# A change to a kernel

A Trainium2 kernel in Tile. Each change is traced through the code before it is run; then its result is given, and at the end why.

## The reference

~~~python
import numpy as np
import jax
import jax.numpy as jnp
def _softmax(x, axis=-1):
    return jax.nn.softmax(x, axis=axis)
def _gelu(x):
    return jax.nn.gelu(x, approximate=True)
def _silu(x):
    return jax.nn.silu(x)
def _sigmoid(x):
    return jax.nn.sigmoid(x)
def _layernorm(x, axis=-1, eps=1e-05):
    m = jnp.mean(x, axis=axis, keepdims=True)
    v = jnp.var(x, axis=axis, keepdims=True)
    return (x - m) / jnp.sqrt(v + eps)
def _scatter_add(tgt, idx, src, axis=0):
    return tgt.at[idx].add(src)
def _segment_sum(src, seg, n):
    return jax.ops.segment_sum(src, seg, n)
kernel_name = 'mk_seq_preln_d1_jaxref_r4_021d00'
def setup_inputs(seed: int=0):
    np.random.seed(seed)
    _w = jnp.asarray
    def _L0_attn_setup():
        import jax, jax.numpy as jnp
        import numpy as np
        B, L, D, H = (2, 512, 256, 16)
        C = D // H
        SCALE = 1.0 / np.sqrt(D).astype(np.float32)
        key = jax.random.key(seed)
        ks = jax.random.split(key, 5)
        return {'x': jax.random.normal(ks[0], (B, L, D), dtype=jnp.float32), 'w_qkv': jax.random.normal(ks[1], (3 * D, D), dtype=jnp.float32) * (1.0 / np.sqrt(D)), 'b_qkv': jax.random.normal(ks[2], (3 * D,), dtype=jnp.float32) * 0.02, 'w_o': jax.random.normal(ks[3], (D, D), dtype=jnp.float32) * (1.0 / np.sqrt(D)), 'b_o': jax.random.normal(ks[4], (D,), dtype=jnp.float32) * 0.02}
    _L0_attn_in = _L0_attn_setup()
    def _L0_ffn_setup():
        import jax, jax.numpy as jnp
        import numpy as np
        E = 8
        G = 4
        LG = 2
        TOPK = 2
        ROUTE_SCALE = 1.0
        def _grouped_mm(x, w, counts):
            counts = counts.astype(jnp.int32)
            if hasattr(jax.lax, 'ragged_dot'):
                return jax.lax.ragged_dot(x, w, counts)
            offs = jnp.cumsum(counts)
            eid = jnp.searchsorted(offs, jnp.arange(x.shape[0]), side='right')
            oh = jax.nn.one_hot(eid, w.shape[0], dtype=x.dtype)
            return jnp.einsum('nd,ne,edh->nh', x, oh, w)
        key = jax.random.key(seed)
        ks = jax.random.split(key, 8)
        bs, slen, dim, hid, shid = (2, 512, 256, 128, 256)
        std = 0.02
        return {'x': jax.random.normal(ks[0], (bs, slen, dim), jnp.float32), 'w_gate': jax.random.normal(ks[1], (E, dim), jnp.float32) * std, 'w1': jax.random.normal(ks[2], (E, dim, hid), jnp.float32) * std, 'w2': jax.random.normal(ks[3], (E, hid, dim), jnp.float32) * std, 'w3': jax.random.normal(ks[4], (E, dim, hid), jnp.float32) * std, 'sw1': jax.random.normal(ks[5], (shid, dim), jnp.float32) * std, 'sw2': jax.random.normal(ks[6], (dim, shid), jnp.float32) * std, 'sw3': jax.random.normal(ks[7], (shid, dim), jnp.float32) * std, 'expert_bias': jnp.zeros((E,), jnp.float32)}
    _L0_ffn_in = _L0_ffn_setup()
    _d = {'L0_attn_x': _L0_attn_in['x'], 'L0_attn_w_qkv': _L0_attn_in['w_qkv'], 'L0_attn_b_qkv': _L0_attn_in['b_qkv'], 'L0_attn_w_o': _L0_attn_in['w_o'], 'L0_attn_b_o': _L0_attn_in['b_o'], 'L0_ffn_w_gate': _L0_ffn_in['w_gate'], 'L0_ffn_w1': _L0_ffn_in['w1'], 'L0_ffn_w2': _L0_ffn_in['w2'], 'L0_ffn_w3': _L0_ffn_in['w3'], 'L0_ffn_sw1': _L0_ffn_in['sw1'], 'L0_ffn_sw2': _L0_ffn_in['sw2'], 'L0_ffn_sw3': _L0_ffn_in['sw3'], 'L0_ffn_expert_bias': _L0_ffn_in['expert_bias']}
    _x0 = _d['L0_attn_x']
    _d['L0_attn_x'] = jax.random.normal(jax.random.fold_in(jax.random.key(seed), 1), (4, 2048, 256), dtype=_x0.dtype)
    del _x0
    return _d
def reference(L0_attn_x, L0_attn_w_qkv, L0_attn_b_qkv, L0_attn_w_o, L0_attn_b_o, L0_ffn_w_gate, L0_ffn_w1, L0_ffn_w2, L0_ffn_w3, L0_ffn_sw1, L0_ffn_sw2, L0_ffn_sw3, L0_ffn_expert_bias):
    def _L0_attn_ref(x, w_qkv, b_qkv, w_o, b_o):
        import jax, jax.numpy as jnp
        import numpy as np
        B, L, D, H = (2, 512, 256, 16)
        C = D // H
        SCALE = 1.0 / np.sqrt(D).astype(np.float32)
        b, l, d = x.shape
        h, c = (H, d // H)
        qkv = jnp.einsum('bld,ed->ble', x, w_qkv) + b_qkv
        q, k, v = jnp.split(qkv, 3, axis=-1)
        q = q.reshape(b, l, h, c)
        k = k.reshape(b, l, h, c)
        v = v.reshape(b, l, h, c)
        attn = jax.nn.softmax(jnp.einsum('blhc,bmhc->bhlm', q, k) * SCALE, axis=-1)
        heads = jnp.einsum('bhlm,bmhc->blhc', attn, v).reshape(b, l, d)
        return jnp.einsum('bld,ed->ble', heads, w_o) + b_o + x
    def _L0_ffn_ref(x, w_gate, w1, w2, w3, sw1, sw2, sw3, expert_bias):
        import jax, jax.numpy as jnp
        import numpy as np
        E = 8
        G = 4
        LG = 2
        TOPK = 2
        ROUTE_SCALE = 1.0
        def _grouped_mm(x, w, counts):
            counts = counts.astype(jnp.int32)
            if hasattr(jax.lax, 'ragged_dot'):
                return jax.lax.ragged_dot(x, w, counts)
            offs = jnp.cumsum(counts)
            eid = jnp.searchsorted(offs, jnp.arange(x.shape[0]), side='right')
            oh = jax.nn.one_hot(eid, w.shape[0], dtype=x.dtype)
            return jnp.einsum('nd,ne,edh->nh', x, oh, w)
        bs, slen, dim = x.shape
        xf = x.reshape(-1, dim)
        N = xf.shape[0]
        logits = xf @ w_gate.T
        scores = jax.nn.softmax(logits.astype(jnp.float32), axis=-1)
        original = scores
        s = (scores + expert_bias).reshape(N, G, E // G)
        group_scores = jax.lax.top_k(s, 2)[0].sum(-1)
        top_groups = jax.lax.top_k(group_scores, LG)[1]
        keep = jnp.zeros((N, G), bool).at[jnp.arange(N)[:, None], top_groups].set(True)
        masked = jnp.where(keep[:, :, None], s, -jnp.inf).reshape(N, E)
        topk_idx = jax.lax.top_k(masked, TOPK)[1]
        weights = (jnp.take_along_axis(original, topk_idx, axis=1) * ROUTE_SCALE).astype(x.dtype)
        counts = jnp.bincount(topk_idx.reshape(-1), length=E)
        flat_idx = topk_idx.reshape(-1)
        routed_in = xf[flat_idx]
        routed_in = (routed_in.astype(jnp.float32) * weights.reshape(-1, 1)).astype(x.dtype)
        h = jax.nn.silu(_grouped_mm(routed_in, w1, counts)) * _grouped_mm(routed_in, w3, counts)
        routed_out = _grouped_mm(h, w2, counts)
        shared = jax.nn.silu(xf @ sw1.T) * (xf @ sw3.T) @ sw2.T
        out = shared.at[flat_idx].add(routed_out)
        return out.reshape(bs, slen, dim)
    x = L0_attn_x
    x = x + _L0_attn_ref(_layernorm(x, axis=-1), L0_attn_w_qkv, L0_attn_b_qkv, L0_attn_w_o, L0_attn_b_o)
    x = x + _L0_ffn_ref(_layernorm(x, axis=-1), L0_ffn_w_gate, L0_ffn_w1, L0_ffn_w2, L0_ffn_w3, L0_ffn_sw1, L0_ffn_sw2, L0_ffn_sw3, L0_ffn_expert_bias)
    return x
_drawn_inputs = setup_inputs
def setup_inputs(seed=0):
    import zlib
    import numpy as np
    out = dict(_drawn_inputs(seed))
    spreads = {'L0_ffn_expert_bias': (0.0, 0.8)}
    factors = {'L0_attn_w_qkv': 2.683,
     'L0_attn_b_qkv': 4.768,
     'L0_attn_b_o': 5.817,
     'L0_ffn_w_gate': 8.0,
     'L0_ffn_w1': 6.951,
     'L0_ffn_w2': 6.058,
     'L0_ffn_w3': 6.819,
     'L0_ffn_sw1': 6.758,
     'L0_ffn_sw2': 6.71,
     'L0_ffn_sw3': 6.699}
    for name, (base, spread) in spreads.items():
        noise = np.random.default_rng([zlib.crc32(name.encode()), seed]).standard_normal(out[name].shape)
        drawn = base * np.exp(spread * noise) if base else spread * noise
        out[name] = jnp.asarray(drawn.astype(out[name].dtype))
    for name, factor in factors.items():
        out[name] = (out[name] * factor).astype(out[name].dtype)
    return out
~~~

## The kernel

This version passes the check below.

~~~python
from contextlib import ExitStack
from collections import deque
import numpy as np
import concourse.bass as bass
import concourse.tile as tile
from concourse import mybir
F32 = mybir.dt.float32
F32R = mybir.dt.float32r
BF16 = mybir.dt.bfloat16
AF = mybir.ActivationFunctionType
ALU = mybir.AluOpType
AX = mybir.AxisListType
PSUM = bass.MemoryType.PSUM
DRAM = bass.MemoryType.DRAM
P = 128
D = 256
H = 16
C = 16
E = 8
HID = 128
QC = 512
TQ = QC // P
VW = 4 * (C + 1) + 15
EPS = 1e-5
SCALE = 1.0 / 16.0
BIG = 3e38
PACE = 0.55
CHAIN = 1
LWAIT = 1
PAT = ("S M1 X S M1 A M1 L X M1",)
def const_array(rows):
    cols, at, parts = {}, 0, []
    def put(name, a):
        nonlocal at
        a = np.broadcast_to(np.asarray(a, np.float32), (P, np.shape(a)[-1]))
        cols[name] = (at, at + a.shape[1])
        parts.append(a)
        at += a.shape[1]
    i = np.arange(P)
    put("ident", np.eye(P))
    put("ones", np.ones((P, P)))
    e = np.arange(E)
    put("tri8", (e[None, :] < e[:, None]).astype(np.float32).reshape(1, -1))
    g = np.arange(4)
    put("tri4", (g[None, :] < g[:, None]).astype(np.float32).reshape(1, -1))
    nt = rows // P
    put("rows", (2 * (np.arange(nt)[None, :, None] * P + i[:, None, None]) + np.arange(2)[None, None, :]).reshape(P, -1))
    return np.ascontiguousarray(np.concatenate(parts, 1)), cols
def pad_array(L):
    pad = np.zeros((32, L), np.float32)
    pad[15] = 1.0
    return pad
def body(tc, B, L, cols, x, wqkv, bqk, bv, wo, bo, wg, w1, w2, w3, sw1, sw2, sw3, ebias, cst, pad, out):
    nc = tc.nc
    V, S, G, T = nc.vector, nc.scalar, nc.gpsimd, nc.tensor
    nchunk = B * L // QC
    NT = B * L // P
    NK = L // P
    NKC = L // QC
    NPER = L // QC
    MXS = 2 * 4 * 2 * NKC // NK
    ctx = ExitStack()
    pool = lambda name, bufs=1, space=None: ctx.enter_context(
        tc.tile_pool(name=name, bufs=bufs, **({"space": space} if space else {})))
    cp = pool("const")
    sb = pool("sb")
    ps_st = pool("ps_st", 2, PSUM)
    ps_av = pool("ps_av", 1, PSUM)
    ps_m = pool("ps_m", 3, PSUM)
    dr = pool("dr", 1, DRAM)
    r2 = lambda a: a.rearrange("p a b -> p (a b)")
    def mtile(name):
        return ps_m.tile([P, 512], F32, tag="m", name=name)
    NOSYNC = mybir.DependencyInfo(mybir.DependencyClass.NoSync, mybir.DependencyReason.DATA)
    chain = [None]
    def core(ins):
        if CHAIN and chain[0] is not None:
            tc.add_manual_dep(ins.ins, chain[0], NOSYNC, reason="order")
        chain[0] = ins.ins.name
    def rows(t, c):
        return t[c * QC:(c + 1) * QC, :].rearrange("(t p) d -> p t d", p=P)
    def xtile(name):
        return sb.tile([P, TQ, D], F32, tag="x", name=name, bufs=3)
    def f4(name, dt=F32):
        return sb.tile([P, 2, QC], dt, tag="f4", name=name, bufs=3)
    def hl(name):
        return [sb.tile([P, 2, QC], F32R, tag="hl", name=f"{name}{q}", bufs=4) for q in "hl"]
    xin = {}
    def load_x(ch):
        xin[ch] = xtile(f"x_{ch}")
        nc.sync.dma_start(xin[ch], rows(x, ch))
    load_x(0)
    cs = cp.tile([P, cst.shape[1]], F32, tag="cs", name="cs")
    nc.scalar.dma_start(cs, cst)
    K = {n: cs[:, a:b] for n, (a, b) in cols.items()}
    ident = K["ident"]
    def weight(name, src, early=False):
        n = src.shape[1]
        tmp = sb.tile([P, 2, n], F32, tag="et" if early else "sth", name=f"wt_{name}", bufs=6 if early else 2)
        (nc.scalar if early else nc.sync).dma_start(tmp, src.rearrange("(t p) n -> p t n", p=P))
        h, l = [cp.tile([P, 2, n], F32R, tag=f"{name}{q}", name=f"{name}{q}") for q in "hl"]
        S.copy(r2(h), r2(tmp))
        V.tensor_tensor(r2(l), r2(tmp), r2(h).bitcast(F32), ALU.subtract)
        return h, l
    b_qk = cp.tile([P, 4], F32, tag="b_qk", name="b_qk")
    nc.scalar.dma_start(b_qk, bqk)
    w_k = weight("w_k", wqkv[:, 256:512], True)
    w_q = weight("w_q", wqkv[:, 0:256], True)
    w_v = weight("w_v", wqkv[:, 512:768], True)
    def small(name, src, shape):
        t = cp.tile(shape, F32, tag=name, name=name)
        nc.scalar.dma_start(t, src)
        return t
    def mm3(o, lhs, rhs, lsl, rsl):
        k = 0
        for t in range(2):
            for a, b in ((0, 0), (0, 1), (1, 0)):
                T.matmul(o, lhs[a][:, t, lsl], rhs[b][:, t, rsl], start=k == 0, stop=k == 5)
                k += 1
    kst = [cp.tile([P, L], F32R, tag=f"kst{i}", name=f"kst{i}") for i in range(4)]
    qst = [cp.tile([P, QC], F32R, tag=f"qst{i}", name=f"qst{i}") for i in range(6)]
    kd = [dr.tile([H, 64, L], F32, tag=f"kd{i}", name=f"kd{i}") for i in range(2)]
    qd = [dr.tile([H, 64, L], F32, tag=f"qd{i}", name=f"qd{i}") for i in range(2)]
    vd = [dr.tile([P, 4, NK, VW], F32, tag=f"vd{i}", name=f"vd{i}") for i in range(2)]
    ad = [dr.tile([H, 32, L], F32, tag=f"ad{i}", name=f"ad{i}") for i in range(2)]
    resd = dr.tile([B * L, D], F32, tag="resd", name="resd")
    nhalf = cp.tile([P, TQ], F32, tag="nhalf", name="nhalf")
    V.memset(nhalf, -0.5)
    def fill_rows(t, r0, h0, h1, tok=slice(0, L)):
        src = pad[r0:r0 + 16, tok]
        nc.sync.dma_start(t[h0:h1, 48:64, tok], src.unsqueeze(0).broadcast_to([h1 - h0, 16, src.shape[1]]))
    def layernorm(X, Y, name):
        st = sb.tile([P, TQ, 6], F32, tag="bnst", name=f"st_{name}", bufs=2)
        mv = sb.tile([P, TQ, 2], F32, tag="bnmv", name=f"mv_{name}", bufs=2)
        rs = sb.tile([P, 2, TQ], F32, tag="bnrs", name=f"rs_{name}", bufs=2)
        for i in range(TQ):
            V.bn_stats(st[:, i, :], X[:, i, :])
            V.bn_aggr(mv[:, i, :], st[:, i, :])
            yield
        V.tensor_scalar(rs[:, 0, :], mv[:, :, 1], EPS, None, ALU.add)
        G.tensor_tensor(rs[:, 0, :], rs[:, 0, :], nhalf, ALU.pow)
        yield
        V.scalar_tensor_tensor(rs[:, 1, :], mv[:, :, 0], -1.0, rs[:, 0, :], ALU.mult, ALU.mult)
        yield
        for i in range(TQ):
            S.activation(Y[:, i, :], X[:, i, :], AF.Identity, scale=rs[:, 0, i:i + 1], bias=rs[:, 1, i:i + 1])
            if i % 2:
                yield
    def to_channels(src, name, keep=None, alloc=None, fast=False):
        f = keep if keep is not None or fast else f4(f"f_{name}")
        h, l = hl(f"t_{name}")
        for c in range(2):
            pt = (alloc or mtile)(f"pt_{name}{c}")
            for i in range(TQ):
                T.transpose(pt[:, i * P:(i + 1) * P], src[:, i, c * P:(c + 1) * P], ident)
            if fast:
                S.copy(h[:, c, :], pt)
                V.tensor_tensor(l[:, c, :], pt, h[:, c, :].bitcast(F32), ALU.subtract)
                if keep is not None:
                    S.copy(f[:, c, :], pt)
            else:
                S.copy(f[:, c, :], pt)
                S.copy(h[:, c, :], f[:, c, :])
                G.tensor_tensor(l[:, c, :], f[:, c, :], h[:, c, :].bitcast(F32), ALU.subtract)
            yield
        return h, l
    mark = {}
    def wait(n):
        for _ in range(n):
            yield
    xTs = {}
    def qk_proj(b, c, m, alloc=None, fast=False):
        n = f"{b}_{c}_{m}"
        xT = xTs[b, c]
        w = w_k if m >= 2 else w_q
        tok = slice(c * QC, (c + 1) * QC)
        pp = (alloc or mtile)(f"pp_{n}")
        mm3(pp, w, xT, slice((m % 2) * P, (m % 2 + 1) * P), slice(0, QC))
        hi = sb.tile([P, QC], F32R, tag="hi", name=f"hi_{n}", bufs=2)
        lo = sb.tile([P, QC], F32R, tag="lo", name=f"lo_{n}", bufs=2)
        if fast:
            S.activation(hi, pp, AF.Identity, bias=b_qk[:, m:m + 1])
            V.scalar_tensor_tensor(lo, pp, b_qk[:, m:m + 1], hi.bitcast(F32), ALU.add, ALU.subtract)
        else:
            f = sb.tile([P, QC], F32, tag="qkf", name=f"qkf_{n}", bufs=2)
            S.activation(f, pp, AF.Identity, bias=b_qk[:, m:m + 1])
            S.copy(hi, f)
            mark["G"] = G.tensor_tensor(lo, f, hi.bitcast(F32), ALU.subtract).ins
        h0 = 8 * (m % 2)
        dst = (kd if m >= 2 else qd)[b % 2]
        for r, src in enumerate((hi, hi, lo) if m >= 2 else (hi, lo, hi)):
            nc.sync.dma_start(dst[h0:h0 + 8, 16 * r:16 * r + 16, tok], src.bitcast(F32))
    def v_proj(b, c, half, alloc=None):
        n = f"{b}_{c}_{half}"
        xT = xTs[b, c]
        pv = (alloc or mtile)(f"pv_{n}")
        for j in range(2):
            i = 2 * half + j
            mm3(pv[:, j * D:(j + 1) * D], xT, w_v, slice(i * P, (i + 1) * P), slice(0, D))
        vt = sb.tile([P, 4, 2, VW], F32, tag="vt", name=f"vt_{n}", bufs=2)
        G.memset(vt, 1.0)
        for j in range(2):
            S.copy(vt[:, :, j, 0:68].rearrange("p g (h c) -> p g h c", c=17)[:, :, :, 0:16],
                   pv[:, j * D:(j + 1) * D].rearrange("p (g h c) -> p g h c", g=4, c=16))
        k0 = c * TQ + 2 * half
        nc.sync.dma_start(vd[b % 2][:, :, k0:k0 + 2, :], vt)
    xls = {}
    def norm(b, c):
        n = f"{b}_{c}"
        xls[b, c] = sb.tile([P, TQ, D], F32, tag="xn", name=f"xl_{n}", bufs=2)
        yield from layernorm(xin[b * NPER + c], xls[b, c], f"a{n}")
    def turn(b, c, alloc=None, fast=False):
        xTs[b, c] = yield from to_channels(xls[b, c], f"x{b}_{c}", alloc=alloc, fast=fast)
    def residual(b, c):
        ch = b * NPER + c
        X, xl = xin.pop(ch), xls.pop((b, c))
        for i in range(TQ):
            G.tensor_tensor(X[:, i, :], X[:, i, :], xl[:, i, :], ALU.add)
            G.tensor_tensor(X[:, i, :], X[:, i, :], b_o, ALU.add)
            yield
        nc.sync.dma_start(rows(resd, ch), X)
    def qkv(b, c):
        load_x(b * NPER + c)
        yield
        yield from norm(b, c)
        yield from turn(b, c)
        yield
        for m in (2, 3, 0, 1):
            qk_proj(b, c, m)
            yield
        for half in range(2):
            v_proj(b, c, half)
            yield
        yield from residual(b, c)
        del xTs[b, c]
    oh = cp.tile([P, NT, 2, E], BF16, tag="oh", name="oh")
    wgt = cp.tile([P, NT, 2], F32, tag="wgt", name="wgt")
    def route(ch, x2T):
        n = f"{ch}"
        r = lambda nm, shape, dt=F32: sb.tile(shape, dt, tag="r_" + nm, name=f"{nm}_{n}", bufs=1)
        lgT = mtile(f"lgT_{n}")
        for t in range(2):
            for i in range(TQ):
                T.matmul(lgT[32 * i:32 * i + 32, 0:P], w_g[:, t, :], x2T[:, t, i * P:(i + 1) * P],
                         start=t == 0, stop=t == 1, tile_position=(0, 32 * i))
        lgs = r("lgs", [P, P])
        S.copy(lgs, lgT[:, 0:P])
        yield
        lg = mtile(f"lg_{n}")
        T.transpose(lg[:, 0:P], lgs, ident)
        l3 = lg[:, 0:P].rearrange("p (t e) -> p t e", e=32)[:, :, 0:E]
        b3 = lambda a, w=E: a.unsqueeze(2).broadcast_to([P, TQ, w])
        mx = r("mx", [P, TQ])
        V.tensor_reduce(mx, l3, AX.X, ALU.max)
        sc = r("sc", [P, TQ, E])
        V.tensor_tensor(sc, l3, b3(mx), ALU.subtract)
        S.activation(sc, sc, AF.Exp)
        yield
        sm = r("sm", [P, TQ])
        V.tensor_reduce(sm, sc, AX.X, ALU.add)
        V.reciprocal(sm, sm)
        V.tensor_tensor(sc, sc, b3(sm), ALU.mult)
        sel = r("sel", [P, TQ, E])
        V.tensor_tensor(sel, sc, e_b.unsqueeze(1).broadcast_to([P, TQ, E]), ALU.add)
        gs = r("gs", [P, TQ, 4])
        s4 = sel.rearrange("p t (g k) -> p t g k", k=2)
        V.tensor_tensor(gs, s4[:, :, :, 0], s4[:, :, :, 1], ALU.add)
        yield
        def rank(val, w, tri, nm):
            gt = r("gt" + nm, [P, TQ, w, w])
            eq = r("eq" + nm, [P, TQ, w, w])
            rk = r("rk" + nm, [P, TQ, w])
            a = val.unsqueeze(2).broadcast_to([P, TQ, w, w])
            o = val.unsqueeze(3).broadcast_to([P, TQ, w, w])
            V.tensor_tensor(gt, a, o, ALU.is_gt)
            V.tensor_tensor(eq, a, o, ALU.is_equal)
            V.tensor_tensor(eq, eq, tri.rearrange("p (a b) -> p a b", a=w).unsqueeze(1).broadcast_to([P, TQ, w, w]), ALU.mult)
            yield
            V.tensor_tensor(gt, gt, eq, ALU.add)
            V.tensor_reduce(rk, gt, AX.X, ALU.add)
            return rk
        rg = yield from rank(gs, 4, K["tri4"], "4")
        kp = r("kp", [P, TQ, 4])
        V.tensor_scalar(kp, rg, 1.5, None, ALU.is_lt)
        k8 = r("k8", [P, TQ, 4, 2])
        V.tensor_tensor(k8, s4, kp.unsqueeze(3).broadcast_to([P, TQ, 4, 2]), ALU.mult)
        kn = r("kn", [P, TQ, 4])
        V.tensor_scalar(kn, kp, -1.0, BIG, ALU.add, ALU.mult)
        V.tensor_tensor(k8, k8, kn.unsqueeze(3).broadcast_to([P, TQ, 4, 2]), ALU.add)
        yield
        rk = yield from rank(k8.rearrange("p t g k -> p t (g k)"), E, K["tri8"], "8")
        yield
        tsl = slice(ch * TQ, (ch + 1) * TQ)
        tm = r("tm", [P, TQ, 2, E])
        for j in range(2):
            V.tensor_scalar(oh[:, tsl, j, :], rk, float(j), None, ALU.is_equal)
        V.tensor_tensor(tm, oh[:, tsl], sc.unsqueeze(2).broadcast_to([P, TQ, 2, E]), ALU.mult)
        V.tensor_reduce(wgt[:, tsl, :], tm, AX.X, ALU.add)
        yield
    ah = cp.tile([P, 2, HID], F32R, tag="ah", name="ah")
    al = cp.tile([P, 2, HID], F32R, tag="al", name="al")
    abT = cp.tile([P, E, 8], F32, tag="abT", name="abT")
    acc8 = cp.tile([8, D], F32, tag="acc8", name="acc8")
    x8 = cp.tile([P, 2, 8], F32, tag="x8", name="x8")
    def tables():
        with tc.issue_after(mark["G"]):
            G.memset(ah.bitcast(F32), 0.0)
            G.memset(al.bitcast(F32), 0.0)
        aT = sb.tile([P, 2, E, 8], F32, tag="aT8", name="aT8", bufs=1)
        bT = sb.tile([P, E, 8], F32, tag="bT8", name="bT8", bufs=1)
        wes = {}
        def load(e):
            wes[e] = sb.tile([P, 2, 2, HID], F32, tag="sth", name=f"we_{e}", bufs=2)
            for q in range(2):
                nc.sync.dma_start(wes[e][:, q], (w1, w3)[q][e].rearrange("(t p) n -> p t n", p=P))
        load(0)
        for e in range(E):
            if e + 1 < E:
                load(e + 1)
            yield from wait(3)
            pa = mtile(f"ta{e}")
            for q in range(2):
                for t in range(2):
                    T.matmul(pa[:, 8 * q:8 * q + 8], wes[e][:, q, t, :], x8[:, t, :], start=t == 0, stop=t == 1)
            S.copy(aT[:, 0, e, :], pa[:, 0:8])
            S.copy(bT[:, e, :], pa[:, 8:16])
        yield
        G.tensor_copy(aT[:, 1], aT[:, 0])
        G.tensor_tensor(abT, bT, aT[:, 0], ALU.mult)
        yield from wait(2)
        pt = mtile("tb")
        T.transpose(pt[:, 0:P], aT.rearrange("p d e j -> p (d e j)"), ident)
        for d in range(2):
            r0 = 64 * d
            S.copy(ah[r0:r0 + 64, d, :], pt[r0:r0 + 64, 0:P])
            V.tensor_tensor(al[r0:r0 + 64, d, :], pt[r0:r0 + 64, 0:P], ah[r0:r0 + 64, d, :].bitcast(F32), ALU.subtract)
        yield
    def moe():
        r = lambda nm, shape, dt=F32: sb.tile(shape, dt, tag="m_" + nm, name=f"m_{nm}", bufs=1)
        big = lambda nm, shape: sb.tile(shape, F32, tag="x", name=f"m_{nm}", bufs=3)
        cs_ = r("cs", [P, E])
        V.tensor_reduce(cs_, oh.rearrange("p t s e -> p e (t s)"), AX.X, ALU.add)
        pc = mtile("m_pc")
        T.matmul(pc[:, 0:E], K["ones"], cs_, start=True, stop=True)
        st = r("st", [P, 2, E + 1])
        G.memset(st, 0.0)
        V.tensor_copy(st[:, 0, 1:E + 1], pc[:, 0:E])
        cur = 0
        for d in (1, 2, 4):
            o, c = st[:, 1 - cur], st[:, cur]
            V.tensor_copy(o[:, 0:d + 1], c[:, 0:d + 1])
            V.tensor_tensor(o[:, d + 1:], c[:, d + 1:], c[:, 1:E + 1 - d], ALU.add)
            cur = 1 - cur
        cum = st[:, cur]
        NR = 2 * NT
        of = oh.rearrange("p t s e -> p (t s) e")
        wf = wgt.rearrange("p t s -> p (t s)")
        wsq = r("wsq", [P, NR])
        G.tensor_tensor(wsq, wf, wf, ALU.mult)
        oj = big("oj", [P, NR, E])
        G.tensor_tensor(oj, of, wsq.unsqueeze(2).broadcast_to([P, NR, E]), ALU.mult)
        ge = sb.tile([P, NR, E + 1], F32, tag="vst", name="m_ge", bufs=2)
        V.tensor_tensor(ge, K["rows"].unsqueeze(2).broadcast_to([P, NR, E + 1]),
                        cum.unsqueeze(1).broadcast_to([P, NR, E + 1]), ALU.is_ge)
        oe = big("oe", [P, NR, E])
        V.tensor_tensor(oe, ge[:, :, 0:E], ge[:, :, 1:E + 1], ALU.subtract)
        w_2 = [sb.tile([P, 4, D], F32, tag="x1", name=f"m_w2{h}", bufs=2) for h in range(2)]
        for h in range(2):
            nc.sync.dma_start(w_2[h], w2[4 * h:4 * h + 4].rearrange("e p n -> p e n"))
        yield
        pg = ps_av.tile([P, QC], F32, tag="av", name="pg")
        GR = 8
        NG = NR // GR
        ows, oTs, ths = {}, {}, {}
        def pick(g):
            sl = slice(g * GR, (g + 1) * GR)
            ob = sb.tile([P, GR, E, 8], BF16, tag="vt", name=f"ob_{g}", bufs=2)
            ow = ows[g] = sb.tile([P, GR, E, 8], F32, tag=("qkf", "lo")[g % 2], name=f"ow_{g}", bufs=2)
            ee = oe[:, sl, :].unsqueeze(3).broadcast_to([P, GR, E, 8])
            V.tensor_tensor(ob, ee, of[:, sl, :].unsqueeze(2).broadcast_to([P, GR, E, 8]), ALU.mult)
            G.tensor_tensor(ow, ee, oj[:, sl, :].unsqueeze(2).broadcast_to([P, GR, E, 8]), ALU.mult)
            pt = mtile(f"mo_{g}")
            obf = ob.rearrange("p r e j -> p (r e j)")
            for q in range(GR // 2):
                T.matmul(pt[:, q * P:(q + 1) * P], obf[:, q * P:(q + 1) * P], identb, start=True, stop=True)
            oT = oTs[g] = sb.tile([P, GR // 2, P], F32R, tag="hi", name=f"oT_{g}", bufs=2)
            V.tensor_copy(r2(oT), pt)
        def hidden(g):
            oT = oTs.pop(g)
            pu = ps_st.tile([P, 2, QC], F32, tag="st", name=f"mu_{g}")
            for q in range(4):
                for h, a in enumerate((ah, al)):
                    T.matmul(pu[:, q // 2, (q % 2) * 256:(q % 2 + 1) * 256], oT[:, q, :], r2(a), start=h == 0, stop=h == 1)
            th = ths[g] = sb.tile([P, GR, HID], F32, tag="et", name=f"mth_{g}", bufs=6)
            r0 = g * GR
            for q in range(4):
                S.activation(th[:, q, :], pu[:, 0, q * HID:(q + 1) * HID], AF.Sigmoid, scale=wf[:, r0 + q:r0 + q + 1])
            V.tensor_tensor(th[:, 4:8, :], pu[:, 1, :].rearrange("p (q h) -> p q h", q=4),
                            wf[:, r0 + 4:r0 + 8].unsqueeze(2).broadcast_to([P, 4, HID]), ALU.mult)
            S.activation(r2(th[:, 4:8, :]), r2(th[:, 4:8, :]), AF.Sigmoid)
        def gather(g):
            th, ow = ths.pop(g), ows.pop(g)
            for q in range(GR):
                ri = g * GR + q
                T.matmul(pg[:, 0:64], th[:, q, :], ow[:, q].rearrange("p e j -> p (e j)"),
                         start=ri == 0, stop=ri == NR - 1)
        for g in range(NG + 2):
            if g < NG:
                pick(g)
            if 1 <= g <= NG:
                hidden(g - 1)
            if g >= 2:
                gather(g - 2)
            yield
        gb = r("gb", [P, E, 8])
        V.tensor_tensor(gb, pg[:, 0:64].rearrange("p (e j) -> p e j", e=E), abT, ALU.mult)
        pr = mtile("m_pr")
        for e in range(E):
            T.matmul(pr[0:8, 0:D], gb[:, e, :], w_2[e // 4][:, e % 4, :], start=e == 0, stop=e == E - 1)
        V.tensor_tensor(acc8, pr[0:8, 0:D], acc8, ALU.add)
        nc.sync.dma_start(out[0:8, :], acc8)
        yield
    def heads_in(b, c, nh, aT, ahl, eng, lag):
        n = f"{b}_{c}"
        w = H * QC // P
        s1 = sb.tile([P, w], F32, tag="s1", name=f"s1_{n}", bufs=1)[0:nh * QC // w, :]
        tok = slice(c * QC, (c + 1) * QC)
        nc.sync.dma_start(s1, ad[b % 2][0:nh, 16, tok].rearrange("h (a n) -> h a n", n=w))
        parts = [(t, min(P, 16 * nh - P * t)) for t in range(2) if 16 * nh > P * t]
        for t, np_ in parts:
            nc.sync.dma_start(aT[0:np_, t, :], ad[b % 2][8 * t:8 * t + np_ // 16, 0:16, tok])
        yield from wait(1 + lag)
        V.reciprocal(s1, s1)
        rd = dr.tile([H * QC], F32, tag="rd", name=f"rd_{n}", bufs=2)
        nc.sync.dma_start(rd[0:nh * QC].rearrange("(p n) -> p n", n=w), s1)
        rb = f4(f"rb_{n}")
        for t, np_ in parts:
            nc.sync.dma_start(rb[0:np_, t, :], rd[8 * t * QC:(8 * t + np_ // 16) * QC].rearrange("(h q) -> h q", q=QC)
                              .unsqueeze(1).broadcast_to([np_ // 16, 16, QC]))
        yield from wait(3 + lag)
        for t, np_ in parts:
            eng.tensor_tensor(aT[0:np_, t, :], aT[0:np_, t, :], rb[0:np_, t, :], ALU.mult)
            S.copy(ahl[0][0:np_, t, :], aT[0:np_, t, :])
            eng.tensor_tensor(ahl[1][0:np_, t, :], aT[0:np_, t, :], ahl[0][0:np_, t, :].bitcast(F32), ALU.subtract)
    def post_a(b, c, ahl=None):
        ch = b * NPER + c
        n = f"{b}_{c}"
        fast = ahl is not None
        R = xtile(f"res_{n}")
        nc.sync.dma_start(R, rows(resd, ch))
        if not fast:
            ahl = hl(f"at_{n}")
            yield from heads_in(b, c, H, f4(f"aT_{n}"), ahl, G, 3 if b == B - 1 else 0)
            yield from wait(2)
        x1 = sb.tile([P, TQ, D], F32, tag="x1", name=f"x1_{n}", bufs=2)
        for half in range(2):
            po = mtile(f"po_{n}_{half}")
            for j in range(2):
                i = 2 * half + j
                mm3(po[:, j * D:(j + 1) * D], ahl, W["w_o"], slice(i * P, (i + 1) * P), slice(0, D))
            V.tensor_tensor(r2(x1[:, 2 * half:2 * half + 2, :]), po, r2(R[:, 2 * half:2 * half + 2, :]), ALU.add)
            yield
        x2 = sb.tile([P, TQ, D], F32, tag="xn", name=f"x2_{n}", bufs=2)
        yield from layernorm(x1, x2, f"b{n}")
        x2T = f4(f"x2T_{n}")
        x2hl = yield from to_channels(x2, f"x2{n}", keep=x2T, fast=fast)
        return ch, n, x1, x2T, x2hl
    last = {}
    def post_first(b, c):
        n = f"{b}_{c}l"
        last["ahl"] = hl(f"at_{n}")
        yield from heads_in(b, c, H - 4, f4(f"aT_{n}"), last["ahl"], G, 3)
    def last_heads(ao):
        pt = mtile("lh0")
        for i in range(TQ):
            T.transpose(pt[:, i * P:(i + 1) * P], ao[:, i * P:(i + 1) * P], ident)
        p4 = pt.rearrange("p (t h w) -> p t h w", t=TQ, w=32)
        rc = sb.tile([P, TQ, 4], F32, tag="rc", name="rc", bufs=1)
        at = sb.tile([P, TQ, P], F32, tag="qkf", name="lh_at", bufs=2)
        G.memset(at, 0.0)
        V.reciprocal(rc, p4[:, :, :, 16])
        V.tensor_tensor(at[:, :, 64:].rearrange("p t (h c) -> p t h c", c=16), p4[:, :, :, 0:16],
                        rc.unsqueeze(3).broadcast_to([P, TQ, 4, 16]), ALU.mult)
        pt = mtile("lh1")
        for i in range(TQ):
            T.transpose(pt[:, i * P:(i + 1) * P], at[:, i, :], ident)
        h, l = last["ahl"]
        S.copy(h[64:, 1, :], pt[64:, :])
        V.tensor_tensor(l[64:, 1, :], pt[64:, :], h[64:, 1, :].bitcast(F32), ALU.subtract)
    def post_b(ch, n, x1, x2T, x2hl, rt, eng=G):
        hT = f4(f"hT_{n}")
        hhl = hl(f"hT_{n}")
        for m in range(2):
            pa = mtile(f"pa_{n}_{m}")
            mm3(pa, W["s_1"], x2hl, slice(m * P, (m + 1) * P), slice(0, QC))
            th = sb.tile([P, QC], F32, tag="sth", name=f"th_{n}_{m}", bufs=2)
            S.activation(th, pa, AF.Tanh, scale=0.5)
            if eng is G:
                yield
            V.scalar_tensor_tensor(th, th, 1.0, pa, ALU.add, ALU.mult)
            yield
            next(rt, None)
            yield
            pb = mtile(f"pb_{n}_{m}")
            mm3(pb, W["s_3"], x2hl, slice(m * P, (m + 1) * P), slice(0, QC))
            V.scalar_tensor_tensor(hT[:, m, :], pb, 0.5, th, ALU.mult, ALU.mult)
            S.copy(hhl[0][:, m, :], hT[:, m, :])
            eng.tensor_tensor(hhl[1][:, m, :], hT[:, m, :], hhl[0][:, m, :].bitcast(F32), ALU.subtract)
            yield
            next(rt, None)
            yield
        yield
        for half in range(2):
            pd = mtile(f"pd_{n}_{half}")
            for j in range(2):
                i = 2 * half + j
                mm3(pd[:, j * D:(j + 1) * D], hhl, W["s_2"], slice(i * P, (i + 1) * P), slice(0, D))
            xv = r2(x1[:, 2 * half:2 * half + 2, :])
            V.tensor_tensor(xv, pd, xv, ALU.add)
            yield
        if ch == 0:
            S.copy(acc8, x1[0:8, 0, :])
            nc.sync.dma_start(out[8:P, :], x1[8:P, 0, :])
            nc.sync.dma_start(out[P:QC, :].rearrange("(t p) d -> p t d", p=P), x1[:, 1:, :])
        else:
            nc.sync.dma_start(rows(out, ch), x1)
    def both(a, b):
        live = [a, b]
        while live:
            for g in list(live):
                try:
                    next(g)
                except StopIteration:
                    live.remove(g)
            yield
    def post(b, c):
        end = b * NPER + c == nchunk - 1
        p = yield from post_a(b, c, last.get("ahl") if end else None)
        ch, x2T = p[0], p[3]
        rt = route(ch, x2T)
        next(rt)
        if ch == 0:
            G.tensor_copy(x8, x2T[:, :, 0:8])
            if B == 1:
                queue.append(tables())
        if not end:
            yield
            yield from post_b(*p, rt)
            yield from rt
        else:
            for _ in rt:
                pass
            yield from both(moe(), post_b(*p, iter(()), V))
    queue = deque()
    def pump(k=1):
        while k > 0 and queue:
            try:
                next(queue[0])
                k -= 1
            except StopIteration:
                queue.popleft()
    def drain(gen=None):
        while queue and (gen is None or gen in queue):
            pump()
    units = [(b, g, c) for b in range(B - 1) for g in range(4) for c in range(NPER)]
    units += [(B - 1, g, c) for h in range(2) for g in range(4) for c in range(h * NPER // 2, (h + 1) * NPER // 2)]
    fresh = [u == 0 or units[u][:2] != units[u - 1][:2] for u in range(len(units))]
    kset = np.cumsum(fresh) - 1
    vst = {}
    def kq(u, p):
        return kst[2 * int(kset[u] % 2) + p], qst[2 * (u % 3) + p]
    def load_k(u, cols):
        b, g, c = units[u]
        for p in range(2):
            h = 4 * g + 2 * p
            nc.sync.dma_start(kq(u, p)[0][:, cols].bitcast(F32), kd[b % 2][h:h + 2, :, cols].rearrange("h r n -> (h r) n"))
    def load_unit(u, keys=True):
        b, g, c = units[u]
        for p in range(2):
            h = 4 * g + 2 * p
            nc.sync.dma_start(kq(u, p)[1].bitcast(F32),
                              qd[b % 2][h:h + 2, :, c * QC:(c + 1) * QC].rearrange("h r n -> (h r) n"))
        if keys and fresh[u]:
            load_k(u, slice(0, L))
    def load_v(u):
        b, g, c = units[u]
        if fresh[u]:
            vst[kset[u]] = sb.tile([P, NK, VW], F32, tag="vst", name=f"vst_{kset[u]}", bufs=2)
            mark["D"] = nc.sync.dma_start(vst[kset[u]], vd[b % 2][:, g]).ins
    later = deque()
    qz = []
    def mx_stream():
        for u in range(len(units)):
            ms = sb.tile([P, 4, TQ, NKC], F32, tag="ms", name=f"ms_{u}", bufs=2)
            for kc in range(NKC):
                for p in range(2):
                    kt_, qt_ = kq(u, p)
                    for qt in range(TQ):
                        for j in range(2):
                            pm = mtile(f"mx_{u}_{kc}{p}{qt}{j}")
                            r0 = 64 * j
                            keys = slice(kc * QC, (kc + 1) * QC)
                            if u == 0:
                                T.matmul(pm, qz[p][:, j, qt * P:(qt + 1) * P], kt_[:, keys], start=True, stop=True)
                            else:
                                core(T.matmul(pm, qt_[r0:r0 + 63, qt * P:(qt + 1) * P], kt_[r0:r0 + 63, keys],
                                              start=True, stop=True))
                            mark["V"] = V.tensor_reduce(ms[:, 2 * p + j, qt, kc:kc + 1], pm, AX.X, ALU.max).ins
                            if (p, qt, kc, j) == (1, TQ - 1, NKC - 1, 1):
                                finish_mx(u, ms)
                            yield
    def finish_mx(u, ms):
        mm = sb.tile([P, 4 * TQ], F32, tag="mm", name=f"mm_{u}", bufs=2)
        V.tensor_reduce(mm, ms.rearrange("p h q k -> p (h q) k"), AX.X, ALU.max)
        def tr():
            pt = mtile(f"mt_{u}")
            ins = T.transpose(pt[0:4 * TQ, 0:P], mm, ident).ins
            mr = sb.tile([4 * TQ, P], F32R, tag="mr", name=f"mr_{u}", bufs=2)
            S.activation(mr, pt[0:4 * TQ, 0:P], AF.Copy, scale=-1.0)
            for p in range(2):
                qt_ = kq(u, p)[1]
                for j in range(2):
                    r0, h = 64 * j + 63, 2 * p + j
                    nc.sync.dma_start(qt_[r0:r0 + 1, :].bitcast(F32).rearrange("o (a n) -> o a n", n=P),
                                      mr[TQ * h:TQ * h + TQ, :].bitcast(F32))
            return ins
        later.append((LWAIT, tr))
    def finish_unit(u, av):
        b, g, c = units[u]
        if u == len(units) - 1:
            ao = sb.tile([P, QC], F32, tag="ao", name=f"ao_{u}", bufs=2)
            S.copy(ao, av)
            last_heads(ao)
            return
        ao = sb.tile([P, QC], F32, tag="ao", name=f"ao_{u}", bufs=2)
        S.copy(ao, av)
        nc.sync.dma_start(ad[b % 2][4 * g:4 * g + 4, :, c * QC:(c + 1) * QC].rearrange("h r n -> (h r) n"), ao)
    pair = []
    def alloc(name):
        if not pair:
            t = ps_st.tile([P, 2, QC], F32, tag="st", name=name)
            pair.extend((t[:, 1, :], t[:, 0, :]))
        return pair.pop()
    def run(gen):
        for _ in gen:
            pass
    def front(c, alloc=alloc):
        run(turn(0, c, alloc, fast=c < 2))
        qk_proj(0, c, 2, alloc, fast=c == 0)
        load_k(0, slice(c * QC, (c + 1) * QC))
    def proj(c, *ms):
        for m in ms:
            qk_proj(0, c, m, alloc)
    def v_pair(c):
        for half in range(2):
            v_proj(0, c, half, alloc)
    def maxima(n):
        for _ in range(n):
            next(mxs)
    load_x(1)
    fill_rows(kd[0], 0, 0, 4)
    fill_rows(qd[0], 16, 0, 4, slice(0, QC))
    load_x(2)
    for i in range(2):
        qz.append(sb.tile([P, 2, QC], F32R, tag="et", name=f"qz{i}", bufs=6))
        V.memset(r2(qz[i]).bitcast(F32), 0.0)
    mxs = mx_stream()
    run(norm(0, 0))
    run(norm(0, 1))
    front(0, mtile)
    qk_proj(0, 0, 0, mtile, fast=True)
    load_unit(0, keys=False)
    for p in range(2):
        for j in range(2):
            r0 = 64 * j
            S.copy(qz[p][r0:r0 + 48, j, :], qst[p][r0:r0 + 48, :].bitcast(F32))
    b_o = small("b_o", bo.partition_broadcast(P), [P, D])
    bvc = small("bvc", bv, [P, 2])
    wob = sb.tile([P, 2, QC], F32, tag="et", name="wob", bufs=6)
    nc.scalar.dma_start(wob[:, :, 0:D], wo.rearrange("(t p) n -> p t n", p=P))
    G.tensor_copy(wob[:, :, D:D + P], bvc.unsqueeze(2).broadcast_to([P, 2, P]))
    pb0 = mtile("bo")
    for t in range(2):
        T.matmul(pb0[:, :D], wob[:, t, D:D + P], wob[:, t, 0:D], start=t == 0, stop=t == 1)
    V.tensor_tensor(b_o, pb0[:, :D], b_o, ALU.add)
    norm2 = norm(0, 2)
    for _ in range(5):
        next(norm2)
    front(1)
    run(residual(0, 0))
    load_x(3)
    run(norm2)
    proj(0, 3, 1)
    v_pair(0)
    maxima(16)
    front(2)
    proj(1, 0, 1)
    fill_rows(qd[0], 16, 0, 4, slice(QC, L))
    load_unit(1)
    proj(1, 3)
    v_pair(1)
    run(residual(0, 1))
    run(norm(0, 3))
    maxima(16)
    front(3)
    v_pair(2)
    run(residual(0, 2))
    maxima(16)
    v_pair(3)
    run(residual(0, 3))
    load_v(0)
    proj(2, 0, 1, 3)
    maxima(16)
    mt = later.popleft()[1]()
    with tc.issue_after(mt):
        proj(3, 0, 1, 3)
    for c in range(4):
        del xTs[0, c]
    def setup():
        yield
        for i in range(2):
            h = 0 if i else 4
            with tc.issue_after(mark["D"]):
                fill_rows(kd[i], 0, h, H)
                fill_rows(qd[i], 16, h, H)
            yield
        with tc.issue_after(mark["G"]):
            G.memset(w_g, 0.0)
            G.tensor_copy(identb, ident)
        nc.sync.dma_start(w_g[:, :, 0:E], wg.rearrange("(t p) n -> p t n", p=P))
        nc.sync.dma_start(e_b, ebias.partition_broadcast(P))
        for n, src in (("w_o", wo), ("s_1", sw1), ("s_3", sw3), ("s_2", sw2)):
            with tc.issue_after(mark["S"]), tc.issue_after(mark["V"]):
                W[n] = weight(n, src)
            yield
    W = {}
    w_g = cp.tile([P, 2, 32], F32, tag="w_g", name="w_g")
    e_b = cp.tile([P, E], F32, tag="e_b", name="e_b")
    identb = cp.tile([P, P], BF16, tag="identb", name="identb")
    LEAD = max(1, NK // 4)
    for _ in range(LEAD * MXS):
        next(mxs, None)
    chain[0] = None
    ready = []
    av = None
    def do_av():
        nonlocal av
        while ready:
            u, kt, es = ready.pop(0)
            if kt == 0:
                av = ps_av.tile([P, QC], F32, tag="av", name=f"av_{u}")
            b, g, c = units[u]
            for q in range(4):
                core(T.matmul(av[32 * q:32 * q + 32, :], vst[kset[u]][:, kt, 17 * q:17 * q + 32], es[q // 2][:, q % 2, :],
                              start=kt == 0, stop=kt == NK - 1, tile_position=(0, 32 * q)))
            if kt == NK - 1:
                finish_unit(u, av)
                if b == B - 1 and g == 3 and u < len(units) - 1:
                    queue.append(post(b, c))
                if u == len(units) - 2:
                    queue.append(post_first(B - 1, NPER - 1))
    nqkv = {}
    credit = [0.0]
    queue.append(setup())
    for u, (b, g, c) in enumerate(units):
        if u % 4 == 0:
            w = u % (4 * NPER) // 4
            if b + 1 < B and w < NPER:
                nqkv[b + 1] = qkv(b + 1, w)
                queue.append(nqkv[b + 1])
            if b and w < NPER:
                queue.append(post(b - 1, w))
            if B > 1 and b == B - 1 and w == 0:
                queue.append(tables())
        for kt in range(NK):
            es = []
            for op in PAT[kt % len(PAT)].split():
                if op == "S":
                    p = len(es)
                    kt_, qt_ = kq(u, p)
                    st = ps_st.tile([P, 2, QC], F32, tag="st", name=f"st_{u}_{kt}_{p}")
                    for j in range(2):
                        r0 = 64 * j
                        core(T.matmul(st[:, j, :], kt_[r0:r0 + 64, kt * P:(kt + 1) * P], qt_[r0:r0 + 64, :], start=True, stop=True))
                    et = sb.tile([P, 2, QC], F32, tag="et", name=f"et_{u}_{kt}_{p}", bufs=6)
                    mark["S"] = S.activation(et, st, AF.Exp, scale=SCALE).ins
                    es.append(et)
                elif op[0] == "M":
                    for _ in range(int(op[1:]) * MXS // 4):
                        next(mxs, None)
                elif op == "A":
                    do_av()
                elif op == "L":
                    for _ in range(len(later)):
                        left, run = later.popleft()
                        if left <= 0:
                            run()
                        else:
                            later.append((left - 1, run))
                elif op == "X":
                    credit[0] += 2.0 if u >= len(units) - 2 else PACE
                    while credit[0] >= 1:
                        credit[0] -= 1
                        pump(1)
            ready.append((u, kt, es))
            if kt == NK - LEAD - 1 and u + 2 < len(units):
                if units[u + 2][0] != units[u][0] and units[u + 2][0] in nqkv:
                    drain(nqkv[units[u + 2][0]])
                load_unit(u + 2)
            if kt == NK // 2 and u + 1 < len(units):
                load_v(u + 1)
    drain()
    do_av()
    while later:
        later.popleft()[1]()
    queue.append(post(B - 1, NPER - 1))
    drain()
    ctx.close()
def _layout(inputs, B, L):
    f = lambda n: np.ascontiguousarray(inputs[n])
    cst, cols = const_array(B * L)
    a = {
        "x": f("L0_attn_x").reshape(B * L, D),
        "wqkv": f("L0_attn_w_qkv").T,
        "bqk": f("L0_attn_b_qkv")[:512].reshape(4, P).T,
        "bv": f("L0_attn_b_qkv")[512:].reshape(2, P).T,
        "wo": f("L0_attn_w_o").T,
        "bo": f("L0_attn_b_o"),
        "wg": f("L0_ffn_w_gate").T,
        "w1": f("L0_ffn_w1"),
        "w2": f("L0_ffn_w2"),
        "w3": f("L0_ffn_w3"),
        "sw1": f("L0_ffn_sw1").T,
        "sw2": f("L0_ffn_sw2").T,
        "sw3": f("L0_ffn_sw3").T,
        "ebias": f("L0_ffn_expert_bias"),
        "cst": cst,
        "pad": pad_array(L),
    }
    return {k: np.ascontiguousarray(v) for k, v in a.items()}, cols
def kernel(**inputs):
    import concourse.bacc as bacc
    from concourse.bass_utils import run_bass_kernel_spmd
    inputs = {k: np.asarray(v) for k, v in inputs.items()}
    B, L, _ = inputs["L0_attn_x"].shape
    a, cols = _layout(inputs, B, L)
    nc = bacc.Bacc("TRN2", target_bir_lowering=False, num_devices=1)
    args = {n: nc.dram_tensor(n, v.shape, mybir.dt.from_np(v.dtype), kind="ExternalInput").ap() for n, v in a.items()}
    out = nc.dram_tensor("out", (B * L, D), F32, kind="ExternalOutput").ap()
    with tile.TileContext(nc) as tc:
        body(tc, B, L, cols, out=out, **args)
    r = run_bass_kernel_spmd(nc, [a], core_ids=[0])
    return r.results[0]["out"].reshape(B, L, D)
~~~

## The check

Each version is built for the chip and then run in the instruction-level simulator with its race detector on. The run must end, and the outputs must be finite and agree with the reference within bounds. A version can fail by a data race, a semaphore race, a deadlock, NaN or inf, wrong values, a read of memory that it has not written, or a refusal by the build. The simulator fills memory that was never written with NaN and refuses most reads of bytes that still belong to an earlier tile. Tile gives a tile its slot at its first write; tiles of one tag take their slots in the order in which the code first writes them, while other ready work may be reordered; a deadlock over slots is found when the kernel is built.

## Change 1, to the kernel above

~~~diff
--- before.py
+++ after.py
@@ -50,7 +50,7 @@
     pad = np.zeros((32, L), np.float32)
     pad[15] = 1.0
     return pad
-def body(tc, B, L, cols, x, wqkv, bqk, bv, wo, bo, wg, w1, w2, w3, sw1, sw2, sw3, ebias, cst, pad, out):
+def body(tc, B, L, cols, x, wqkv, bqk, bst, bv, wo, bo, wg, w1, w2, w3, sw1, sw2, sw3, ebias, cst, pad, out):
     nc = tc.nc
     V, S, G, T = nc.vector, nc.scalar, nc.gpsimd, nc.tensor
     nchunk = B * L // QC
@@ -106,6 +106,8 @@
     nc.scalar.dma_start(b_qk, bqk)
     w_k = weight("w_k", wqkv[:, 256:512], True)
     w_q = weight("w_q", wqkv[:, 0:256], True)
+    b_st = cp.tile([P, 6], F32, tag="b_st", name="b_st")
+    nc.scalar.dma_start(b_st, bst)
     w_v = weight("w_v", wqkv[:, 512:768], True)
     def small(name, src, shape):
         t = cp.tile(shape, F32, tag=name, name=name)
@@ -644,10 +646,27 @@
     def run(gen):
         for _ in gen:
             pass
+    def spread(w, name):
+        t = sb.tile([P, 2, 2, 4, 64], F32R, tag="et", name=name, bufs=6)
+        V.memset(t.rearrange("p q t h r -> p (q t h r)").bitcast(F32), 0.0)
+        for q in range(2):
+            for k in range(2):
+                S.copy(t[:, q, k, :, 0:48].rearrange("p h (r i) -> p h r i", i=16),
+                       w[q][:, k, 0:64].rearrange("p (h i) -> p h i", i=16).unsqueeze(2).broadcast_to([P, 4, 3, 16]))
+        return [t[:, q].rearrange("p t h r -> p t (h r)") for q in range(2)]
+    def stack(c, q, p, alloc, dst):
+        n = f"{q}{c}{p}"
+        ps = alloc(f"sk_{n}")
+        mm3(ps, first[q], xTs[0, c], slice(p * P, (p + 1) * P), slice(0, QC))
+        f = sb.tile([P, QC], F32, tag="qkf", name=f"sf_{n}", bufs=2)
+        hi = sb.tile([P, QC], F32R, tag="hi", name=f"sh_{n}", bufs=2)
+        S.activation(f, ps, AF.Identity, bias=b_st[:, 2 * q + p:2 * q + p + 1])
+        S.copy(hi, f)
+        V.scalar_tensor_tensor(dst, hi.bitcast(F32), b_st[:, 4 + q:5 + q], f, ALU.mult, ALU.add)
     def front(c, alloc=alloc):
         run(turn(0, c, alloc, fast=c < 2))
-        qk_proj(0, c, 2, alloc, fast=c == 0)
-        load_k(0, slice(c * QC, (c + 1) * QC))
+        for p in range(2):
+            stack(c, 0, p, alloc, kst[p][:, c * QC:(c + 1) * QC])
     def proj(c, *ms):
         for m in ms:
             qk_proj(0, c, m, alloc)
@@ -658,22 +677,20 @@
         for _ in range(n):
             next(mxs)
     load_x(1)
-    fill_rows(kd[0], 0, 0, 4)
-    fill_rows(qd[0], 16, 0, 4, slice(0, QC))
     load_x(2)
     for i in range(2):
         qz.append(sb.tile([P, 2, QC], F32R, tag="et", name=f"qz{i}", bufs=6))
-        V.memset(r2(qz[i]).bitcast(F32), 0.0)
+        G.memset(r2(qz[i]).bitcast(F32), 0.0)
     mxs = mx_stream()
+    first = [spread(w_k, "first_k"), spread(w_q, "first_q")]
     run(norm(0, 0))
     run(norm(0, 1))
     front(0, mtile)
-    qk_proj(0, 0, 0, mtile, fast=True)
-    load_unit(0, keys=False)
     for p in range(2):
+        stack(0, 1, p, alloc, qst[p])
         for j in range(2):
-            r0 = 64 * j
-            S.copy(qz[p][r0:r0 + 48, j, :], qst[p][r0:r0 + 48, :].bitcast(F32))
+            r = slice(64 * j, 64 * j + 64)
+            (G.tensor_copy if j else S.copy)(qz[p][r, j, :], qst[p][r, :].bitcast(F32))
     b_o = small("b_o", bo.partition_broadcast(P), [P, D])
     bvc = small("bvc", bv, [P, 2])
     wob = sb.tile([P, 2, QC], F32, tag="et", name="wob", bufs=6)
@@ -690,18 +707,18 @@
     run(residual(0, 0))
     load_x(3)
     run(norm2)
-    proj(0, 3, 1)
     v_pair(0)
     maxima(16)
+    proj(0, 0, 1, 2, 3)
     front(2)
-    proj(1, 0, 1)
-    fill_rows(qd[0], 16, 0, 4, slice(QC, L))
+    fill_rows(qd[0], 16, 0, 4)
+    proj(1, 0)
     load_unit(1)
-    proj(1, 3)
     v_pair(1)
     run(residual(0, 1))
     run(norm(0, 3))
     maxima(16)
+    proj(1, 1, 2, 3)
     front(3)
     v_pair(2)
     run(residual(0, 2))
@@ -709,13 +726,16 @@
     v_pair(3)
     run(residual(0, 3))
     load_v(0)
-    proj(2, 0, 1, 3)
     maxima(16)
     mt = later.popleft()[1]()
     with tc.issue_after(mt):
-        proj(3, 0, 1, 3)
-    for c in range(4):
-        del xTs[0, c]
+        proj(2, 0, 2)
+    def rest():
+        for c, m in ((3, 0), (3, 2), (2, 1), (3, 1), (2, 3), (3, 3)):
+            qk_proj(0, c, m)
+            yield
+        for c in range(4):
+            del xTs[0, c]
     def setup():
         yield
         for i in range(2):
@@ -761,6 +781,7 @@
                     queue.append(post_first(B - 1, NPER - 1))
     nqkv = {}
     credit = [0.0]
+    queue.append(rest())
     queue.append(setup())
     for u, (b, g, c) in enumerate(units):
         if u % 4 == 0:
@@ -816,6 +837,13 @@
     queue.append(post(B - 1, NPER - 1))
     drain()
     ctx.close()
+def stack_bias(b):
+    t = np.zeros((2, 2, 2, 4, 16), np.float32)
+    for q, b0 in enumerate((256, 0)):
+        t[q, :, :, 0:3] = b[b0:b0 + 64].reshape(2, 2, 1, 16)
+    t[0, :, :, 3, 15] = 1.0
+    r = np.arange(P) % 64 // 16
+    return np.concatenate([t.reshape(4, P).T] + [-(r == k)[:, None].astype(np.float32) for k in (2, 1)], 1)
 def _layout(inputs, B, L):
     f = lambda n: np.ascontiguousarray(inputs[n])
     cst, cols = const_array(B * L)
@@ -836,6 +864,7 @@
         "ebias": f("L0_ffn_expert_bias"),
         "cst": cst,
         "pad": pad_array(L),
+        "bst": stack_bias(f("L0_attn_b_qkv")),
     }
     return {k: np.ascontiguousarray(v) for k, v in a.items()}, cols
 def kernel(**inputs):
~~~

### Trace

1. The hunks in order.
 - `body` gains `bst`.
 - A [P, 6] constant `b_st` is loaded on the ACT queue.
 - New `spread` builds two tiles of tag "et". New `stack` uses one PSUM tile plus tags "qkf" and "hi" and writes a slice of `kst` or `qst`.
 - `front` writes `kst[p]` through `stack` in place of `qk_proj(0, c, 2)` and `load_k`.
 - `fill_rows(kd[0], 0, 0, 4)` and the early `qd[0]` fill go. The `qz` memset moves to GpSimd.
 - `qst[0..1]` come from `stack`, and the `qz` copies cover 64 rows, half of them on GpSimd.
 - The `proj` calls are reordered, and `fill_rows(qd[0], 16, 0, 4)` now covers all tokens.
 - A generator `rest` is queued ahead of `setup`.
 - `stack_bias` and the `bst` input are added.

2. Does `stack` give the rows that the DRAM route gave? For K the old rows per head were hi, hi, lo, then pad with row 63 equal to 1. `spread` copies each head's 16 columns to r = 0, 1, 2 and leaves columns 48 to 63 zero. `stack` forms `hi * b_st[4+q] + f`. For q = 0 the column is -1 where r == 2, so rows 0 to 31 store f rounded to F32R, rows 32 to 47 store f - hi, and row 63 stores 0 + bias 1. For q = 1 the column is -1 where r == 1: hi, lo, hi, with row 63 equal to 0. That matches `(hi, lo, hi)` and the zero half of `pad`. The layout holds.

3. Do the biases and shapes line up? `t.reshape(4, P).T` gives column 2q+p, with partitions (j, r, 16). `b[b0:b0+64].reshape(2, 2, 1, 16)` gives (p, j), and b0 is 256 for K and 0 for Q. The concatenation has 4 + 1 + 1 = 6 columns, as `b_st` has. `first[q][a][:, t, p*128:(p+1)*128]` holds heads 2p and 2p+1 at 64 rows each, which is what `kq(0, p)` expects in `kst[p]` and `qst[p]`.

4. Are the operands legal? The GpSimd memset and copies touch only SBUF. The last operation in `stack` reads `f` and `hi` from SBUF, both starting at partition 0, so no quadrant mismatch arises. The PSUM read is by ScalarE. `S.copy` in `spread` reads F32R weights without a bitcast; no printed line forbids it, and a copy keeps their value.

5. Can the "et" slots lock? First writes run wt_w_k, wt_w_q, wt_w_v, qz0, qz1, first_k, first_q, wob, then the `et_0_*` tiles, over 6 slots. first_q (7th) needs the slot of wt_w_k, whose readers are the weight split emitted before. wob (8th) takes wt_w_q's. The 9th takes wt_w_v's; the readers of qz0 and qz1 end with the 4 × 16 = 64 maxima emitted before the main loop, and first_k is last read in `front(3)`, also before the loop. A spread tile is 2·2·4·64·4 = 4096 bytes, the size of [P, 2, 512] in F32, so the tag does not grow. No cycle.

6. Does the wider `qz` copy alter the maxima? Row 63 of `qst` is 0 at that point, so the K row of ones contributes 0 to unit 0's maxima. The later row 63 DMA of `finish_mx` writes `qst`, not `qz`. Closed.

7. Is `rest` pumped before its data are loaded? Each kt has two X, giving 1.1 pumps. `load_unit(2)` at u = 0, kt = 11 reads `qd[0]` columns 1024 to 1535, written by `proj(2, 0, 2)` before the loop. `load_unit(3)` at u = 1, kt = 11 comes after about 30 pumps; `(3, 0)` is the first step of `rest`. Unit 4 is fresh, and its `load_k` at u = 2, kt = 11 needs m = 2 for c = 0..3: c = 0 and 1 by `proj`, c = 2 by `proj(2, 0, 2)`, c = 3 by the second step of `rest`. Heads 4 to 7 get pad rows from `setup`, which starts after the 6 yields of `rest`. Those loads follow their writes.

8. Who now writes rows 48 to 63 of `kd[0]` for heads 0 to 3? `qk_proj` writes only `dst[h0:h0 + 8, 16 * r:16 * r + 16, tok]` for r = 0, 1, 2, which is rows 0 to 47. `fill_rows` writes `t[h0:h1, 48:64, tok]`. The call `fill_rows(kd[0], 0, 0, 4)` is deleted. The remaining fills of `kd` are in `setup`: `h = 0 if i else 4` and `fill_rows(kd[i], 0, h, H)`, so i = 0 covers heads 4 to 15 of `kd[0]` and i = 1 covers heads 0 to 15 of `kd[1]`. The `qd[0]` fill for heads 0 to 3 was kept, but its `kd[0]` counterpart was not replaced. So `kd[0][0:4, 48:64, :]` has no writer in the whole kernel.

9. Is that region read? In batch 0 group 0 no longer loads `kd`, since `front` fills `kst` and its `load_k` call is gone. But the buffers alternate as `kd[b % 2]`, and the input is (4, 2048, 256), so B = 4. NPER = 4, so batch 0 has units 0 to 15, batch 1 units 16 to 31, and batch 2 starts at u = 32 with g = 0, c = 0, a fresh unit. At u = 30, kt = 11, `load_unit(32)` calls `load_k(32, slice(0, L))`, which runs `kd[0][h:h + 2, :, cols].rearrange("h r n -> (h r) n")` for h = 0 and h = 2. The `:` takes all 64 rows, rows 48 to 63 included. `drain(nqkv[2])` just before only ensures that rows 0 to 47 were written.

10. What follows from that read? The 16 rows per head are DRAM bytes never written, NaN in the simulator. They land in `kst` partitions 48 to 63 and 112 to 127. The score matmul contracts all of `kt_[r0:r0 + 64, ...]`; zero Q rows times NaN remain NaN, and row 63 no longer carries the 1 that subtracts the maximum. Every batch 2 score of heads 0 to 3 would be NaN if the run went on. The first event is the unwritten read itself.

11. Weighing. The stacked rows, biases, slots and reordered loads hold. The one fault is certain on every schedule: the deleted pad fill for `kd[0]` heads 0 to 3 leaves rows 48 to 63 unwritten until batch 2 loads them at unit 30. The forecast is a read of memory that was never written, with NaN as the consequence downstream.

Verdict before the run: it reads memory that it has not written, or goes out of bounds (chance of passing: 4 in 100).

### Result

The version produced NaN or inf.

~~~text
NonfiniteError: kd0_108 has 65536 nan elements, 25%
~~~

## Trying a fix

Steps 8 to 10 already found this fault. `kd0_108` is `kd[0]`; a load of `[2, 64, 2048]` has 262144 elements, and 2 heads × 16 pad rows × 2048 tokens give the 65536 NaNs, 25%. The repair supplies those rows in `setup`, where `kd[1]` already gets all heads.

~~~diff
--- before.py
+++ after.py
@@ -742,5 +742,5 @@
             h = 0 if i else 4
             with tc.issue_after(mark["D"]):
-                fill_rows(kd[i], 0, h, H)
+                fill_rows(kd[i], 0, 0, H)
                 fill_rows(qd[i], 16, h, H)
             yield
~~~

Pad rows 48 to 63 of `kd[0]` now cover heads 0 to 15, with row 63 equal to 1, long before `load_unit(32)`. The `qd` fills keep `h`, since `fill_rows(qd[0], 16, 0, 4)` remains. The wider DMA has the shape already used for `kd[1]`, adds no tile, and touches heads that batch 0 never loads. The remaining risk is a race or a wrong value that the NaN hid; slot orders for "et" and "hl" look sound. Chance of passing: 91 in 100.

The patched version passed the check.

The pass confirms that the wider `kd` fill closes the gap, and that no race, deadlock or wrong value lay behind the NaN; the patched version was not run on a chip. It cures the fault and keeps the stacked start whole. It gives up only a narrower fill: heads 0 to 3 of `kd[0]` are padded in `setup`. Restoring the early `fill_rows(kd[0], 0, 0, 4)` would supply the same rows, which no run tried.

## Why change 1 failed

The rule is the check's: the simulator fills memory that was never written with NaN. Before the change, `fill_rows(kd[0], 0, 0, 4)` protected these rows; one fill served both batch 0 and batch 2, because `qk_proj` leaves the pad rows alone.

The output on a chip could be wrong too (not run). Row 63 of Q carries minus the maximum, so leftover DRAM bytes in K's row 63 could scale it differently for each key and spoil the softmax of those heads.

The trace in hindsight. The forecast had the right fault, though its verdict said an unwritten read and the result files it under NaN or inf. Step 8 decided it, by listing every writer of rows 48 to 63 of `kd[0]`; step 9 found the reader in batch 2. Both hold. The failing run already showed that the build accepted the operands of step 4 and found no cycle in the "et" slots of step 5. The values of steps 2 and 3 were settled only by the patched version, which keeps those lines and agrees with the reference within bounds.

To carry over. When a change builds a first batch's operand on chip and drops the fill of its DRAM buffer, check whether a later batch reuses that buffer through an index such as `b % 2`, and whether another fill was skipping the rows now left without a writer.
